# A change to a kernel

A Trainium2 kernel in raw Bass. Each change is traced through the code before it is run; then its result is given, and at the end why.

## The inputs

From the reference program:

~~~python
kernel_name = 'mk_lm_tower_d2_tok_ids768_r4_9cca65'
~~~

The reference program's inputs, by name, type and shape:

~~~text
x: int32 [4, 1024]
L0_tok_embed_matrix: float32 [50257, 192]
L0_attn_W_in: float32 [192, 384]
L0_attn_conv_w: float32 [192, 1, 3]
L0_attn_conv_b: float32 [192]
L0_attn_B: float32 [192, 8]
L0_attn_C: float32 [192, 8]
L0_attn_D: float32 [192]
L0_attn_W_out: float32 [192, 192]
L0_ffn_g1: float32 [192]
L0_ffn_b1: float32 [192]
L0_ffn_g2: float32 [192]
L0_ffn_b2: float32 [192]
L0_ffn_Wr: float32 [192]
L0_ffn_br: float32 []
L0_ffn_Wq: float32 [192, 192]
L0_ffn_bq: float32 [192]
L0_ffn_Wk: float32 [192, 192]
L0_ffn_bk: float32 [192]
L0_ffn_Wv: float32 [192, 192]
L0_ffn_bv: float32 [192]
L0_ffn_Wo: float32 [192, 192]
L0_ffn_bo: float32 [192]
L0_ffn_Wm: float32 [192, 192]
L0_ffn_bm: float32 [192]
L0_ffn_W1: float32 [192, 768]
L0_ffn_bf1: float32 [768]
L0_ffn_W2: float32 [768, 192]
L0_ffn_bf2: float32 [192]
L1_attn_w_attn: float32 [192, 576]
L1_attn_b_attn: float32 [576]
L1_attn_w_proj: float32 [192, 192]
L1_attn_b_proj: float32 [192]
L1_attn_w_mem: float32 [192, 384]
L1_attn_b_mem: float32 [384]
L1_attn_w_alpha: float32 [384, 192]
L1_attn_b_alpha: float32 [192]
L1_attn_memory_features: float32 [1, 100, 192]
L1_ffn_w1: float32 [768, 192]
L1_ffn_g1: float32 [192]
L1_ffn_w2: float32 [192, 768]
L1_ffn_g2: float32 [768]
~~~

## The kernel

This version passes the check below. Parts that the changes do not touch are left out, as marked.

~~~python
from contextlib import ExitStack
import concourse.bass as bass
from concourse import mybir
F32 = mybir.dt.float32
BF16 = mybir.dt.bfloat16
I32 = mybir.dt.int32
ALU = mybir.AluOpType
ACT = mybir.ActivationFunctionType
AX = mybir.AxisListType
P = 128
D = 192
CH = 96
NB = 4
NPAIR = NB // 2
L = 1024
T = L // P
HT = T // 2
HALF = 512
H = 12
DH = D // H
# ... lines 21 to 27 left out
NSEL = max(1, int(round(0.15 * L)))
QC = NSEL // 2
QP = 80
# ... lines 31 to 34 left out
K_PARTS = (0, 1, 0, 2, 0, 1)
KP = 6 * DH
NH = 2
TILES = 4
STEPS = 9
HEADS = 2 * H
NSTEP = HEADS * STEPS
RING = 5
RING0 = 4
KRING = 4
# ... lines 45 to 65 left out
UNIT_AT = {u: n for n, u in enumerate(ALL_UNITS)}
# ... lines 67 to 69 left out
def build(nc, A, out):
    ctx = ExitStack()
    with ctx:
        def sb(name, shape, dt=F32):
            return ctx.enter_context(nc.sbuf_tensor(name, shape, dt))
        def pb(name, shape, dt=F32):
            return ctx.enter_context(nc.psum_tensor(name, shape, dt))
        def sem(name):
            return ctx.enter_context(nc.semaphore(name))
        ident = sb("ident", [P, P])
        identb = sb("identb", [P, P], BF16)
        earlier = sb("earlier", [P, P])
# ... lines 82 to 113 left out
        ST = [pb("ST0", [P, 2 * HALF]), pb("ST1", [P, 2 * HALF])]
        S = [pb("S0", [P, HALF]), pb("S1", [P, HALF])]
        PV = pb("PV", [P, HALF])
        MT = pb("MT", [P, 2 * HALF], BF16)
# ... lines 118 to 120 left out
        ring4 = [ST[0][:, 0:HALF], ST[0][:, HALF:2 * HALF], ST[1][:, 0:HALF], ST[1][:, HALF:2 * HALF]]
# ... lines 122 to 124 left out
        E0 = Er[:, 0:RING0 * W0].rearrange("p (r n) -> p r n", r=RING0)
        junkr = Er[:, 2 * W0:2 * W0 + L]
        KS = sb("KS", [KP + 4, KRING, L], BF16)
        QS = sb("QS", [KP + 4, KRING, L], BF16)
        acc_out = sb("acc_out", [P, 2, HALF])
        acc0 = acc_out[:, :, 0:3 * 2 * QP]
# ... lines 131 to 135 left out
        nmp = sb("nmp", [P, T, 2])
        nm = sb("nm", [P, T, 2])
        nms = sb("nms", [P, 2, T, 2, 2], BF16)
# ... lines 139 to 142 left out
        slots = []
        for x in range(2):
# ... lines 145 to 149 left out
            o.X = sb("X" + nx, [P, T, D])
# ... lines 151 to 175 left out
            o.QS0 = sb("QS0" + nx, [KP + 4, H, 2 * QP], BF16)
# ... lines 177 to 203 left out
            o.R2 = [ring4[2 * x], ring4[2 * x + 1]]
            o.S = S[x][:, :]
            o.O = [PV[:, :], MTf][x]
            o.D2 = [o.O, o.S]
            o.scr_k0 = nc.dram_tensor("scr_k0" + nx, (3, D, L), BF16, kind="Internal").ap()
            o.scr_k = nc.dram_tensor("scr_k" + nx, (3, D, L), BF16, kind="Internal").ap()
            o.scr_q = nc.dram_tensor("scr_q" + nx, (3, D, L), BF16, kind="Internal").ap()
            o.scr_q0 = nc.dram_tensor("scr_q0" + nx, (3, D, 2 * QP), BF16, kind="Internal").ap()
        scr_m = nc.dram_tensor("scr_m", (3, D, MSP), BF16, kind="Internal").ap()
        slot_i = Er[:, 2560:2560 + 2 * QP].bitcast(I32).rearrange("p (a n) -> p a n", a=2)
        memt = Er[0:CH + 1, 0:2 * MS].rearrange("p (c n) -> p c n", c=2)
        memn = Er[0:MS, 256:256 + D]
        w1q = Er[:, 512:512 + 768].bitcast(BF16).rearrange("p (t d) -> p t d", t=T)
        w2q = Er[:, 1280:1280 + 768].bitcast(BF16).rearrange("p (t f) -> p t f", t=2)
        splm = Er[0:CH, 2048:2048 + 3 * MSP].bitcast(BF16).rearrange("p (a c n) -> p a c n", a=3, c=2)
# ... lines 219 to 225 stand in the diff
        s = {n: sem("s_" + n) for n in names}
        block = ctx.enter_context(nc.Block())
        ovw = out.rearrange("(q x) (a t p) d -> x a q p t d", x=2, a=2, p=P)
        def cm(w, p=CH):
            return w.rearrange("(c p) n -> p c n", p=p)
        def stack(scr, c, part):
            return scr[part, c * CH:(c + 1) * CH, :].rearrange("(h p) n -> p h n", p=DH)
# ... lines 233 to 237 left out
            return [o.spl0[:, :, m, :] for m in range(2)]
        def pieces_1(o):
            return [dst[:, :, j * HALF:(j + 1) * HALF] for dst in (o.kc, o.qc) for j in range(NH)]
        KR = ("kr0", "kr1", "kr2", "kr3")
        QR = ("qr0", "qr1", "qr2", "qr3")
# ... lines 243 to 249 stand in the diff
            def load(dst, src):
                sp.dma_start(dst, src, allow_slow_non_contiguous=True).then_inc(s["loaded"], 16)
                n[0] += 1
            load(win[:], cm(A["L0_attn_W_in"]))
            load(wout[:], cm(A["L0_attn_W_out"]))
# ... lines 255 to 277 left out
            sp.wait_ge(s["pd"], 2)
            for c in range(2):
                sp.dma_start(scr_m[:, c * CH:(c + 1) * CH, :].rearrange("a r n -> r a n"), splm[:, :, c, :]).then_inc(s["mw"], 16)
            sp.wait_ge(s["mw"], 32)
            for c in range(2):
                for j in range(6):
                    sp.dma_start(ksm[DH * j:DH * j + DH, 6 * c:6 * c + 6, :], stack(scr_m, c, K_PARTS[j])).then_inc(s["mr"], 16)
            def load_head(dst, scr, h, parts, done):
                for j in range(6):
                    sp.dma_start(dst[DH * j:DH * j + DH, h % KRING, :], scr[parts[j], h * DH:(h + 1) * DH, :]).then_inc(s[done], 16)
            def write(p, o, scr, c, src, lo, done):
                sp.wait_ge(o.s["lo"], p * 14 + lo)
                sp.dma_start(scr[:, c * CH:(c + 1) * CH, :].rearrange("a r n -> r a n"), src).then_inc(o.s[done], 16)
            def keys0(p, o, heads):
# ... lines 292 to 300 stand in the diff
                    c = h // 6
                    sp.wait_ge(o.s[("kw0", "kw1")[c]], p * 32 + 32)
                    if m < KRING:
                        sp.wait_ge(s["st0"], p * 72 + 3 * (2 * H + m - KRING + 1))
                    else:
                        sp.wait_ge(s["stile"], p * NSTEP + STEPS * (m - KRING) + 9)
                    load_head(KS, o.scr_k, h, K_PARTS, KR[h % KRING])
                    sp.wait_ge(o.s[("qw0", "qw1")[c]], p * 16 + 16)
                    load_head(QS, o.scr_q, h, Q_PARTS, QR[h % KRING])
            for p in range(NPAIR):
                for o in slots:
                    write(p, o, o.scr_k0, 0, o.spl[:, :, 0, :], 2, "kw0")
                    write(p, o, o.scr_k0, 1, o.spl[:, :, 1, :], 4, "kw1")
                    if o is a:
                        keys0(p, a, range(KRING))
                for o in slots:
                    sp.wait_ge(o.s["lo"], p * 14 + 6)
                    for c in range(2):
                        sp.dma_start(o.scr_q0[:, c * CH:(c + 1) * CH, :].rearrange("a r n -> r a n"), o.spl0[:, :, c, :]).then_inc(s["q0w"], 16)
                    sp.wait_ge(s["q0w"], p * 64 + (o.x * 32 + 32))
                    for c in range(2):
                        for j in range(6):
                            sp.dma_start(o.QS0[DH * j:DH * j + DH, 6 * c:6 * c + 6, :], stack(o.scr_q0, c, Q_PARTS[j])).then_inc(s["q0r"], 16)
                keys0(p, a, range(KRING, H))
                keys0(p, z, range(H))
                for c in range(2):
# ... lines 327 to 329 left out
                    if c == 0:
                        heads1(p, a, range(KRING))
                heads1(p, a, range(KRING, H))
                heads1(p, z, range(H))
                for half in range(2):
                    for o in slots:
                        sp.wait_ge(o.s["outs"], p * 4 + 2 * half + 2)
                        sp.dma_start(ovw[o.x, half][p], o.HS[:, HT * half:HT * half + HT, :]).then_inc(o.s["stored"], 16)
            for o in slots:
                sp.wait_ge(o.s["stored"], NPAIR * 32 + 32)
# ... lines 340 to 342 left out
        def _(g):
            k = [0]
            def link(ins):
                k[0] += 1
                ins.then_inc(s["plink"], 1)
                g.wait_ge(s["plink"], k[0])
            made = [0]
            def const(ins):
                made[0] += 1
                ins.then_inc(s["consts"], 1)
                g.wait_ge(s["consts"], made[0])
            g.dma_start(tok_i[:], A["x"].rearrange("b (t p) -> p (b t)", p=P), allow_slow_non_contiguous=True).then_inc(s["tokens"], 16)
            link(g.memset(ident[:], 0.0))
            link(g.affine_select(out=ident[:], in_=ident[:], compare_op=ALU.not_equal, fill=1.0, base=0, pattern=[[-1, P]], channel_multiplier=1))
            const(g.tensor_copy(identb[:], ident[:]))
            link(g.memset(earlier[:], 1.0))
# ... lines 359 to 365 stand in the diff
            link(g.memset(vm[:], 0.0))
            const(g.memset(vm[:, :, DH:DH + 1], 1.0))
            const(g.memset(memt[CH:CH + 1, :, :], 1.0))
            const(g.memset(splm[:, :, :, :], 0.0))
            const(g.memset(acc_mem[:], 0.0))
            for o in slots:
                const(g.memset(o.NTS[CH:CH + 1, :, :], 1.0))
                link(g.memset(o.QS0[KP:KP + 4, :, :], 0.0))
# ... lines 374 to 390 left out
                    b = 2 * p + o.x
                    g.indirect_dma_start(o.U[:, t, :], None, A["L0_tok_embed_matrix"][:],
                                         bass.IndirectOffsetOnAxis(ap=tok_i[:, b * T + t:b * T + t + 1], axis=0)).then_inc(o.s["gathered"], 16)
            g.wait_ge(s["tokens"], 16)
# ... lines 395 to 400 stand in the diff
                if p + 1 < NPAIR:
                    for o in slots:
                        g.wait_ge(o.s["evac"], p * 28 + 30)
                        gather(p + 1, o)
                for half in range(2):
                    for o in slots:
# ... lines 407 to 409 left out
                        rsqrt(o, o.rn[:, h], o.tp[:, h], RMS_EPS, h).then_inc(o.s["hrms"], 1)
        @block.tensor
        def _(pe):
            pe.wait_ge(s["consts"], NCONST)
            pe.wait_ge(s["filled"], 3)
            pe.wait_ge(s["loaded"], LOADED)
            for c in range(2):
                nc.tensor.transpose(S[0][0:CH, c * P:c * P + MS], memn[:, c * CH:(c + 1) * CH], ident[0:MS, 0:MS]).then_inc(s["pp"], 1)
            pe.wait_ge(s["pa"], 1)
            for m in range(2):
                for c in range(2):
                    r = CH + c
                    ins = nc.tensor.matmul(S[1][0:CH, m * P:m * P + MS], wmem[0:r, c, m * CH:(m + 1) * CH], memt[0:r, c, :], start=c == 0, stop=c == 1)
# ... lines 423 to 490 left out
            def outproj(p, o):
                pe.wait_ge(o.s["gated"], p * 2 + 2)
                for i in range(4):
                    if i >= 2:
                        pe.wait_ge(s["h1"], at(p, o, 4, i - 1))
# ... lines 496 to 499 left out
                    ins.then_inc(s["outproj"], 1)
            def logits(p, o):
# ... lines 502 to 506 left out
                ins.then_inc(s["logit"], 1)
                project(p, o, 0, wk, 0, o.XT, HALF, 2)
            def scores_row(p, o):
                pe.wait_ge(s["score"], at(p, o, 1, 1))
                pe.wait_ge(o.s["resid"], p * 14 + 4)
                for t in range(T):
                    ins = nc.tensor.transpose(o.ST[:, t * P:(t + 1) * P], o.sc[:, t:t + 1].to_broadcast([P, P]), ident[:])
                ins.then_inc(s["srow_turned"], 1)
                for j in range(3):
                    for t in range(T):
                        lhs = o.X[:, t, j * CH:(j + 1) * CH] if j < 2 else ones[:, 0:CH]
                        ins = nc.tensor.matmul(o.O[0:CH, 16 + j:17 + j], lhs, o.sc[:, t:t + 1], start=t == 0, stop=t == T - 1)
                ins.then_inc(s["pooled"], 1)
            def pick(p, o):
                pe.wait_ge(s["picks"], at(p, o, 2, 2))
                for c in range(2):
                    for t in range(T):
                        ins = nc.tensor.matmul(o.S[0:CH, c * 2 * QP:(c + 1) * 2 * QP], o.X[:, t, c * CH:(c + 1) * CH], o.PSEL[:, t, :],
                                               start=t == 0, stop=t == T - 1)
                ins.then_inc(s["gathersel"], 1)
            def queries0(p, o):
                pe.wait_ge(s["nts"], at(p, o, 2, 2))
                pe.wait_ge(s["srow_copied"], at(p, o, 1, 1))
# ... lines 530 to 563 stand in the diff
                    if j % 3 == 0 and j:
                        pe.wait_ge(s["acc0"], p * 4 + j // 3)
                    for kt in range(T):
                        for a in range(2):
                            h, row = 2 * j + a, a * VP + kt % 2 * VW
                            ins = nc.tensor.matmul(PV[row:row + VC, (j % 3) * 2 * QP:(j % 3 + 1) * 2 * QP], o.V[:, kt, h % H, :],
                                                   E0[:, h % RING0, kt * 2 * QP:(kt + 1) * 2 * QP], start=kt < 2, stop=kt >= T - 2)
                    ins.then_inc(s["pv0"], 2)
# ... lines 572 to 603 stand in the diff
            def context(p, o):
                pe.wait_ge(s["ctxn"], at(p, o, 3, 3))
                for c in range(2):
                    for q in range(2):
                        ins = nc.tensor.transpose(o.R2[0][0:CH, (2 * c + q) * QP:(2 * c + q + 1) * QP], o.CX[:, q, c * CH:(c + 1) * CH], ident[0:QP, 0:QP])
                ins.then_inc(s["ctxt"], 1)
                for t in range(T):
                    ins = nc.tensor.transpose(o.D2[t // HT][:, t % HT * P:(t % HT + 1) * P], o.rank[:, t:t + 1].to_broadcast([P, P]), ident[:])
                ins.then_inc(s["rank_turned"], 1)
            def attended(p, o):
                pe.wait_ge(s["ctxtc"], at(p, o, 1, 1))
                for q in range(2):
                    for c in range(2):
                        r = CH + c
                        ins = nc.tensor.matmul(o.R2[1][0:QP, q * D:(q + 1) * D], o.CXT[0:r, c, q * QP:(q + 1) * QP], wo[0:r, c, :], start=c == 0, stop=c == 1)
                ins.then_inc(s["att"], 1)
            def mix(p, o):
                pe.wait_ge(s["mixin"], at(p, o, 2, 2))
                pe.wait_ge(s["pt"], at(p, o, 1, 1))
# ... lines 623 to 660 left out
                    evacuated(p, o, 3)
                project(p, o, 6 + 4 * c, wat, D, o.XT, HALF, 2, (c,), between if c else None)
                project(p, o, 8 + 4 * c, wat, 0, o.XT, HALF, 2, (c,), between if c else None)
            def bank_free(p, what):
                n = RING_AT[what]
# ... lines 666 to 672 stand in the diff
            def unit(p, what):
                kind, h, u = what
                k = h % KRING
                if kind == "ctx":
                    pe.wait_ge(s["accout"], p * 3 * HEADS + 3 * h + u + 1)
# ... lines 678 to 685 stand in the diff
                        ins = nc.tensor.transpose(bank[:, t * P:(t + 1) * P], acc_out[:, u, t * P:(t + 1) * P], ident[:])
                elif kind == "ctxm":
                    for t in range(4):
                        ins = nc.tensor.transpose(bank[:, t * P:(t + 1) * P], acc_mem[:, t * P:(t + 1) * P], ident[:])
                elif u < 16:
                    ins = nc.tensor.matmul(bank, QS[0:KP, k, (u // 2) * P:(u // 2 + 1) * P], KS[0:KP, k, (u % 2) * HALF:(u % 2 + 1) * HALF],
                                           start=True, stop=True)
                else:
                    for t in range(4):
                        qt = 4 * (u - 16) + t
# ... lines 696 to 702 stand in the diff
                            unit(p, ("max", h, u))
                def maxrow(h):
                    if h == HEADS:
                        return
                    pe.wait_ge(s["rowmax"], base + h + 1)
                    bank = S3b[bank_free(p, ("row", h, 0))]
                    for t in range(T):
                        ins = nc.tensor.transpose(bank[KP:KP + 4, t * P:(t + 1) * P], nms[:, h % 2, t, :, :].rearrange("p a c -> p (a c)"), identb[:])
                    ins.then_inc(s["mturned"], 1)
                def scores(h, j):
                    i = h * STEPS + j
                    k = h % KRING
                    pe.wait_ge(s["exps"], p * NSTEP + i + 1)
                    if j == 0:
                        pe.wait_ge(s["mcopied"], base + h + 2)
                    if j < 8:
                        half, m = j // 4, j % 4
                        for kt in (2 * m, 2 * m + 1):
                            ins = nc.tensor.matmul(ST[i % 2][:, (kt % 2) * HALF:(kt % 2 + 1) * HALF], KS[0:KP + 4, k, kt * P:(kt + 1) * P],
                                                   QS[0:KP + 4, k, half * HALF:(half + 1) * HALF], start=True, stop=True)
                    else:
                        for half in range(NH):
                            ins = nc.tensor.matmul(ST[i % 2][0:MS, half * HALF:(half + 1) * HALF], ksm[0:KP + 4, h % H, 0:MS],
                                                   QS[0:KP + 4, k, half * HALF:(half + 1) * HALF], start=True, stop=True)
                    ins.then_inc(s["stile"], 1)
                def weigh(h, run):
                    half, first = run // 2, STEPS * h + 2 * run
                    pe.wait_ge(s["exps"], p * NSTEP + first + 4)
                    if run % 2 == 0 and (h or half):
                        pe.wait_ge(s["accout"], p * 3 * HEADS + 3 * h + half)
# ... lines 733 to 737 left out
                def weigh_memory(h):
                    i = STEPS * h + 8
                    pe.wait_ge(s["exps"], p * NSTEP + i + 3)
                    pe.wait_ge(s["accout"], p * 3 * HEADS + 3 * h + 2)
# ... lines 742 to 914 left out
        def _(act):
            A_ = nc.scalar.activation
            act.wait_ge(s["consts"], NCONST)
            act.wait_ge(s["filled"], 3)
            act.wait_ge(s["pp"], 2)
            A_(memt[0:CH, :, :], S[0][0:CH, 0:2 * P].rearrange("p (c n) -> p c n", c=2)[:, :, 0:MS], ACT.Copy).then_inc(s["pa"], 1)
            act.wait_ge(s["pp"], 3)
            A_(splm[:, 0, :, 0:MS], S[1][0:CH, 0:2 * P].rearrange("p (c n) -> p c n", c=2)[:, :, 0:MS], ACT.Copy).then_inc(a.s["hi"], 1)
            act.wait_ge(s["pp"], 4)
            A_(vm[:, :, 0:DH], ST[0][0:MS, 0:D].rearrange("p (h d) -> p h d", h=H), ACT.Copy).then_inc(s["pa"], 1)
            act.wait_ge(s["pd"], 1)
            A_(splm[:, 1, :, 0:MS], R1[:, 0, 0:2 * MSP].rearrange("p (c n) -> p c n", c=2)[:, :, 0:MS], ACT.Copy).then_inc(s["pa"], 1)
# ... lines 927 to 929 left out
            A_(wb2[:, 0:3, :], ST[0][:, 0:HALF].bitcast(BF16)[:, 0:3 * D].rearrange("p (f d) -> p f d", f=3), ACT.Copy).then_inc(a.s["evac"], 2)
            A_(wb2[:, 3:6, :], ST[0][:, HALF:2 * HALF].bitcast(BF16)[:, 0:3 * D].rearrange("p (f d) -> p f d", f=3), ACT.Copy).then_inc(z.s["evac"], 2)
            def evac(p, o, job, dst, scale=None, bias=None):
                for i in range(4):
# ... lines 934 to 938 left out
                    else:
                        ins = A_(d, o.D2[i % 2][0:CH, :], ACT.Identity, scale=cols[:, c, scale:scale + 1], bias=cols[:, c, bias:bias + 1])
                    ins.then_inc(o.s["evac"], 1)
            def cut(p, o, group, pieces, width):
                def mid(i):
                    act.wait_ge(o.s["resid"], p * 14 + i + 1)
                    A_(pieces[i - group][:, 1, :], R1[:, i % 2, 0:width], ACT.Copy).then_inc(o.s["mid"], 1)
                for i in range(group, group + len(pieces)):
                    act.wait_ge(o.s["proj"], p * 14 + i + 1)
                    A_(pieces[i - group][:, 0, :], o.R2[i % 2][0:CH, 0:width], ACT.Copy).then_inc(o.s["hi"], 1)
# ... lines 949 to 951 left out
            def vcopy(p, o, use):
                for i in range(4):
                    act.wait_ge(o.s["vproj"], p * 8 + 4 * use + i + 1)
                    A_(o.V[:, 2 * i:2 * i + 2, :, 0:DH], o.D2[i % 2][:, 0:2 * D].rearrange("p (t h d) -> p t h d", t=2, h=H), ACT.Copy).then_inc(o.s["vcopied"], 1)
            def inproj(p, o, c):
                for i in range(4):
                    n, half = 4 * c + i, i % 2
                    act.wait_ge(o.s["inproj"], p * 8 + n + 1)
                    if i < 2:
                        A_(o.XC[:, c, 2 + half * HALF:2 + (half + 1) * HALF], o.R2[n % 2][0:CH, :], ACT.Copy).then_inc(o.s["inproj_out"], 1)
                    else:
                        if c == 1:
                            act.wait_ge(o.s["gated"], p * 2 + 1)
                        A_(o.Z[:, half * HALF:(half + 1) * HALF], o.R2[n % 2][0:CH, :], ACT.Silu).then_inc(o.s["inproj_out"], 1)
            def conv(p, o, c):
# ... lines 967 to 996 stand in the diff
                        if h:
                            act.wait_ge(s["units"], p * NUNITS + UNIT_AT["ctx", h - 1, part] + 1)
                        A_(acc_out[:, part, :], PV[:, :], ACT.Copy).then_inc(s["accout"], 1)
                    else:
                        if h:
                            act.wait_ge(s["units"], p * NUNITS + UNIT_AT["ctxm", h - 1, 0] + 1)
                        A_(acc_mem[0:2 * VW, :], PV[0:2 * VW, :], ACT.Copy).then_inc(s["accout"], 1)
                def mcopy(h):
                    act.wait_ge(s["mturned"], base + h + 1)
                    A_(QS[KP:KP + 4, h % KRING, :], S3b[RING_AT["row", h, 0] % SBANKS][KP:KP + 4, :], ACT.Copy).then_inc(s["mcopied"], 1)
                mcopy(0)
                for i in range(NSTEP):
                    h, j = i // STEPS, i % STEPS
                    g = i % RING
                    act.wait_ge(s["stile"], p * NSTEP + i + 1)
                    act.wait_ge(s["pv"], p * NSTEP + i + 1)
                    if j < 8:
                        A_(E[:, g, :], ST[i % 2][:, :], ACT.Exp).then_inc(s["exps"], 1)
                    else:
                        A_(E[0:MS, g, :], ST[i % 2][0:MS, :], ACT.Exp).then_inc(s["exps"], 1)
                    if j == 6:
                        out_sums(h, 0)
                    elif j == 7 and h + 1 < HEADS:
# ... lines 1020 to 1022 left out
                out_sums(HEADS - 1, 1)
                out_sums(HEADS - 1, 2)
            def gelu(p, o, half):
                if half:
                    act.wait_ge(o.s["ffn"], p * 4 + 2)
                for f in range(FC):
                    i = half * FC + f
                    act.wait_ge(o.s["hidden"], p * 12 + i + 1)
                    A_(o.hid[:, f, :], o.R2[i % 2], ACT.Gelu).then_inc(o.s["gelu"], 1)
            def bit_gelu(p, o, t):
# ... lines 1033 to 1035 left out
                A_(o.HG[:, t % HT, :], o.ST[:, 0:F], ACT.Gelu, scale=o.gsc[:, t:t + 1]).then_inc(o.s["bgelu"], 1)
                act.wait_ge(o.s["bgelu"], p * 8 + t + 1)
                A_(junkg, o.HG[:, t % HT, :], ACT.Square, accum_out=o.ss[:, t:t + 1]).then_inc(o.s["hss"], 1)
            act.wait_ge(s["mw"], 32)
            for p in range(NPAIR):
# ... lines 1041 to 1049 left out
                for o in slots:
                    act.wait_ge(s["logit"], at(p, o, 1, 1))
                    A_(o.sc1[:], o.O[:, 0:T], ACT.Exp, scale=-1.0).then_inc(s["expz"], 1)
                    cut(p, o, 0, pieces_k0(o), HALF)
                for o in slots:
                    act.wait_ge(s["srow_turned"], at(p, o, 1, 1))
                    A_(o.srow, o.ST[:, :], ACT.Copy).then_inc(s["srow_copied"], 1)
                for o in slots:
                    act.wait_ge(s["gathersel"], at(p, o, 1, 1))
                    for c in range(2):
                        A_(o.NTS[0:CH, c, :], o.S[0:CH, c * 2 * QP:(c + 1) * 2 * QP], ACT.Identity, scale=cols[:, c, 2:3], bias=cols[:, c, 3:4]).then_inc(s["nts"], 1)
# ... lines 1061 to 1064 left out
                for o in slots:
                    act.wait_ge(s["ctxt"], at(p, o, 1, 1))
                    A_(o.CXT[0:CH, :, :], o.R2[0][0:CH, 0:4 * QP].rearrange("p (c n) -> p c n", c=2), ACT.Copy).then_inc(s["ctxtc"], 1)
                for o in slots:
                    act.wait_ge(s["att"], at(p, o, 1, 1))
                    A_(o.ATS[:, :, :], o.R2[1][0:QP, 0:2 * D].rearrange("p (q d) -> p q d", q=2), ACT.Copy).then_inc(s["atts"], 1)
# ... lines 1071 to 1089 left out
                for o in slots:
                    for i in range(4):
# ... lines 1092 to 1094 left out
                        A_(o.e2[:, i % 2, :, :], o.D2[i % 2][:, 0:2 * D].rearrange("p (t d) -> p t d", t=2), ACT.Exp, scale=-1.0).then_inc(s["alphae"], 1)
                for o in slots:
                    evac(p, o, 6, o.XT)
                for o in slots:
                    for i in range(4):
                        half, c = i // 2, i % 2
                        act.wait_ge(s["qturned"], at(p, o, 4, i + 1))
                        A_(o.XQT[:, c, half * HALF:(half + 1) * HALF], o.D2[i % 2][0:CH, :].bitcast(BF16)[:, 0:HALF], ACT.Copy).then_inc(s["qcopied"], 1)
# ... lines 1103 to 1105 left out
                for t in range(T):
                    for o in slots:
# ... lines 1108 to 1110 left out
                        A_(o.HQT[:, t % 2, :], o.S.bitcast(BF16)[:, 0:F], ACT.Copy).then_inc(o.s["hcopied"], 1)
# ... lines 1112 to 1115 left out
        def _(ve):
            v = nc.vector
            k = [0]
            def link(ins):
                k[0] += 1
                ins.then_inc(s["vlink"], 1)
                ve.wait_ge(s["vlink"], k[0])
            v.memset(nmp[:], 0.0).then_inc(s["reduced"], 2)
            v.memset(nm[:], 0.0).then_inc(s["reduced0"], 2)
            v.memset(nms[:].rearrange("p a t c d -> p (a t c d)"), 0.0).then_inc(s["mcopied"], 1)
            v.memset(rec[:, 0:2], 0.0).then_inc(s["ex0"], 4)
            v.memset(rec[:, 2:4], 0.0).then_inc(s["exps"], 2)
            v.memset(rec[:, 4:6], 0.0).then_inc(s["pv"], RING)
            v.memset(rec[:, 6:8], 0.0).then_inc(s["pv0"], RING0)
# ... lines 1130 to 1135 left out
            v.memset(KS[KP:KP + 2, :, :], 1.0).then_inc(s["filled"], 1)
            link(v.memset(ksm[KP:KP + 4, :, :], 1.0))
            v.memset(ksm[KP:KP + 2, :, :], 0.0).then_inc(s["filled"], 1)
            ve.wait_ge(s["filled"], 3)
            ve.wait_ge(s["consts"], NCONST)
            ve.wait_ge(s["loaded"], LOADED)
# ... lines 1142 to 1152 left out
            v.tensor_reduce(wsum[0:CH, 1:2], w2, AX.XY, ALU.add, apply_absolute_value=True).then_inc(s["pd"], 1)
# ... lines 1154 to 1211 left out
            def rank_tokens(p, o):
                ve.wait_ge(s["srow_copied"], at(p, o, 1, 1))
# ... lines 1214 to 1220 left out
                v.tensor_tensor(o.rank[:], o.rank[:], o.cnt[:, 2, :], ALU.add).then_inc(s["picks"], 1)
                ve.wait_ge(s["picks"], at(p, o, 2, 1))
                v.tensor_scalar(o.notsel[:], o.rank[:], float(NSEL), None, ALU.is_ge)
                for t in range(T):
                    ins = v.tensor_scalar(o.PSEL[:, t, :], slot[:].rearrange("p a n -> p (a n)"), o.rank[:, t:t + 1], None, ALU.is_equal)
                ins.then_inc(s["picks"], 1)
# ... lines 1227 to 1240 left out
            def chain(base, h, rows, tiles, kinds):
                if h > 0:
                    ve.wait_ge(s["rowmax"], base + h)
                link(v.tensor_reduce(nm[0:rows, 0:tiles, 0:1], nmp[0:rows, 0:tiles, :], AX.X, ALU.max, negate=True))
                link(v.tensor_copy(nms[0:rows, h % 2, 0:tiles, 0:kinds, 0], nm[0:rows, 0:tiles, 0:kinds]))
# ... lines 1246 to 1252 stand in the diff
                    link(v.tensor_reduce(o.sum0[:, 8 * r:8 * r + 8, :], src.rearrange("p n (a d) -> p n d a", a=2)[:, :, 0:VC, :], AX.X, ALU.add))
                    link(v.reciprocal(o.rec0[:, 8 * r:8 * r + 8], o.sum0[:, 8 * r:8 * r + 8, DH]))
                    for n in range(4 * r, 4 * r + 4):
                        g, j, q = n // 6, n // 2 % 3, n % 2
# ... lines 1257 to 1273 stand in the diff
                ve.wait_ge(s["rank_turned"], at(p, o, 1, 1))
                for q in range(2):
                    for j in range(2):
                        ins = v.tensor_scalar(o.PT[0:QC, q, j * HALF:(j + 1) * HALF], o.D2[j][0:QC, :], rowslot[0:QC, q:q + 1], None, ALU.is_equal)
                ins.then_inc(s["pt"], 1)
# ... lines 1279 to 1288 left out
                stats(p, o, o.U)
            def add(o, i, done):
                v.tensor_tensor(o.HS[:, 2 * i:2 * i + 2, :], o.D2[i % 2][:, 0:2 * D].rearrange("p (t d) -> p t d", t=2), o.HS[:, 2 * i:2 * i + 2, :], ALU.add).then_inc(done, 1)
            def ffn(p, o, half):
                for i in (2 * half, 2 * half + 1):
# ... lines 1294 to 1300 stand in the diff
                o = slots[h // H]
                cols_h = slice((h % H) * DH, (h % H + 1) * DH)
                ve.wait_ge(s["units"], p * NUNITS + n + 1)
                if kind == "ctx":
                    if h or u:
                        last = UNIT_AT["ctx", h - 1 + u, 1 - u]
                        ve.wait_ge(s["reduced"], p * NUNITS + last + 3)
                    src = bank.rearrange("p (t a d) -> p t d a", t=4, a=TILES)
                    link(v.tensor_reduce(vsum, src[:, :, 0:VC, :], AX.X, ALU.add))
                    link(v.reciprocal(rec[:, 0:4], vsum[:, :, DH]))
                    v.tensor_tensor(o.U[:, 4 * u:4 * u + 4, cols_h], vsum[:, :, 0:DH], rec[:, 0:4].unsqueeze(2).to_broadcast([P, 4, DH]), ALU.mult).then_inc(s["reduced"], 1)
                elif kind == "ctxm":
# ... lines 1313 to 1315 left out
                    dst = o.X[:, :, cols_h].rearrange("p (a t) d -> p t a d", a=NH)
                    inv = rec[:, 4:12].rearrange("p (t a) -> p t a", t=4)
                    link(v.reciprocal(inv, src[:, :, :, DH]))
                    v.tensor_tensor(dst, src[:, :, :, 0:DH], inv.unsqueeze(3).to_broadcast([P, 4, NH, DH]), ALU.mult).then_inc(s["reduced"], 1)
                elif u < 16:
                    v.tensor_reduce(nmp[:, u // 2, u % 2:u % 2 + 1], bank, AX.X, ALU.max).then_inc(s["reduced"], 1)
                else:
                    j = 4 * (u - 16)
                    if j == 0:
                        ve.wait_ge(s["rowmax"], base + h)
                    v.tensor_reduce(nm[:, j:j + 4, 1], bank[:, 0:4 * MSP].rearrange("p (t n) -> p t n", t=4)[:, :, 0:MS], AX.X, ALU.max,
                                    negate=True).then_inc(s["reduced"], 1)
                if kind == "max" and u == SCORE_UNITS - 1:
                    ve.wait_ge(s["reduced"], p * NUNITS + n + 3)
                    ve.wait_ge(s["mturned"], base + max(h - 1, 0))
# ... lines 1331 to 1345 left out
            def quantise(p, o):
# ... lines 1347 to 1355 left out
                for t in range(T):
                    link(v.tensor_scalar(o.X[:, t, :], o.X[:, t, :], o.qsc[:, t:t + 1], MAGIC, ALU.mult, ALU.add))
                    v.tensor_scalar(o.XQ[:, t, :], o.X[:, t, :], MAGIC, None, ALU.subtract).then_inc(s["quant"], 1)
# ... lines 1359 to 1362 left out
            def scales(p, o, half):
                h = slice(HT * half, HT * half + HT)
                ve.wait_ge(o.s["hrms"], p * 2 + half + 1)
# ... lines 1366 to 1381 left out
            for p in range(NPAIR):
# ... lines 1383 to 1392 left out
                for o in slots:
                    ve.wait_ge(o.s["stored"], p * 32 + 32)
                    for i in range(4):
                        ve.wait_ge(s["outproj"], at(p, o, 4, i + 1))
                        v.tensor_tensor(o.HS[:, 2 * i:2 * i + 2, :], o.D2[i % 2][:, 0:2 * D].rearrange("p (t d) -> p t d", t=2), o.U[:, 2 * i:2 * i + 2, :], ALU.add).then_inc(s["h1"], 1)
                    ve.wait_ge(s["h1"], at(p, o, 4, 4))
# ... lines 1399 to 1401 left out
                for o in slots:
                    ve.wait_ge(s["expz"], at(p, o, 1, 1))
                    link(v.tensor_scalar(o.sc1[:], o.sc1[:], 1.0, None, ALU.add))
                    v.reciprocal(o.sc[:], o.sc1[:]).then_inc(s["score"], 1)
                    ve.wait_ge(s["score"], at(p, o, 1, 1))
# ... lines 1407 to 1489 left out
~~~

## The check

Each version is built for the chip and then run in the instruction-level simulator with its race detector on. The run must end, and the outputs must be finite and agree with the reference within bounds. A version can fail by a data race, a semaphore race, a deadlock, NaN or inf, wrong values, a read of memory that it has not written, or a refusal by the build. The simulator fills memory that was never written with NaN and refuses most reads of bytes that still belong to an earlier tile. The race detector takes semaphore waits and drains, with what follows from them, as order. Queue order serves between TensorE's matmuls and transposes, except in the row-tile case below; on another engine it does not order a compute instruction's write after an earlier compute instruction's read, whatever the distance. It also counts as data races, when nothing orders them, two engines on one PSUM bank and 32-partition quadrant, reads included; two matmuls from different row tiles of one tiling mode into one bank and quadrant; and two Pool instructions in which different Q7 cores both read or both write the same 16 partitions, the cores being counted from each operand's start partition. A wait on an engine's compute instruction covers its earlier compute instructions. Most reads of SBUF or PSUM bytes last written under another tensor's name are refused, padding included.

## Change 1, to the kernel above

~~~diff
--- before.py
+++ after.py
@@ -219,7 +219,7 @@
         wmem = slots[0].XT
         w1 = slots[0].X[:, 0:FC, :]
         w2 = slots[0].R[0:CH, 0:2 * F].rearrange("p (t f) -> p t f", t=2)
-        names = """loaded consts tokens outproj h1 logit expz score srow_turned srow_copied picks rank_turned pt gathersel nts
+        names = """qones loaded consts tokens outproj h1 logit expz score srow_turned srow_copied picks rank_turned pt gathersel nts
             units0 reduced0 units reduced rowmax mturned mcopied acc0 ctxr accout st0 ex0 pv0 ctxn ctxt ctxtc att atts
             pooled mixin mixed merged stile exps pv alpha alphae fusedx fproj h3 quant qturned qcopied
             vlink plink filled pp pa pd kr0 kr1 kr2 kr3 qr0 qr1 qr2 qr3 q0w q0r mw mr""".split()
@@ -243,7 +243,16 @@
         loads = []
         a, z = slots
         SUMS0 = [[MTf, MTf, MTf], [z.R2[0], z.R2[1], z.S]]
-        SUMS0_AT = (13, 14, 15)
+        GROUP = 4
+        GROUPS = HEADS // GROUP
+        REST = 2 * QP - P
+        MAXIMA0 = 2 * GROUP + 2
+        ROWS = GROUPS + HEADS
+        SUMS0_AT = {2: 0, 5: 1, 7: 2}
+        KG = [KS, QS]
+        KGR = [KR, QR]
+        LOADS0 = HEADS // (2 * KRING)
+        LOADS = LOADS0 + HEADS // KRING
         @block.sync
         def _(sp):
             n = [0]
@@ -292,9 +301,10 @@
                 for h in heads:
                     m = o.x * H + h
                     sp.wait_ge(o.s["kw0" if h < 6 else "kw1"], p * 32 + 16)
-                    if m >= KRING:
-                        sp.wait_ge(s["st0"], p * 72 + 3 * (m - KRING + 1))
-                    load_head(KS, o.scr_k0, h, K_PARTS, KR[h % KRING])
+                    if m >= 2 * GROUP:
+                        sp.wait_ge(s["st0"], p * 72 + 3 * (m - 2 * GROUP + 1))
+                    g = m // GROUP
+                    load_head(KG[g % 2], o.scr_k0, h, K_PARTS, KGR[g % 2][h % KRING])
             def heads1(p, o, heads):
                 for h in heads:
                     m = o.x * H + h
@@ -359,7 +369,7 @@
             const(g.affine_select(out=earlier[:], in_=earlier[:], compare_op=ALU.is_gt, fill=0.0, base=0, pattern=[[-1, P]], channel_multiplier=1))
             const(g.memset(ones[:], 1.0))
             const(g.memset(neghalf[:], -0.5))
-            link(g.iota(slot_i, pattern=[[QC, 2], [1, QP]], base=0, channel_multiplier=0))
+            link(g.iota(slot_i, pattern=[[QP, 2], [1, QP]], base=0, channel_multiplier=0))
             const(g.tensor_copy(slot[:], slot_i))
             link(g.iota(rowslot_i[:], pattern=[[QC, 2]], base=0, channel_multiplier=1))
             const(g.tensor_copy(rowslot[:], rowslot_i[:]))
@@ -395,6 +405,12 @@
             for o in slots:
                 gather(0, o)
             for p in range(NPAIR):
+                if p:
+                    g.wait_ge(s["stile"], p * NSTEP)
+                    for o in slots:
+                        g.wait_ge(o.s["hrms"], p * 2)
+                g.memset(QS[KP:KP + 2, :, :], 1.0).then_inc(s["qones"], 1)
+                g.wait_ge(s["qones"], p + 1)
                 for n in range(5):
                     for o in slots:
                         inverse_deviation(p, o, n, {1: LN_EPS, 4: RMS_EPS}.get(n))
@@ -530,34 +546,44 @@
                 project(p, o, 4, wq, 0, o.NTS, 2 * QP, 1)
                 values(p, o, 0, wv, 0)
             def selected(p):
-                base = p * 48
-                def units0(h, us):
+                base = p * ROWS
+                def unit0(g, x):
+                    if g == GROUPS:
+                        return
+                    o, n = slots[g * GROUP // H], MAXIMA0 * g + x
+                    half = x % 2
+                    keys = KG[g % 2][0:KP, :, half * HALF:(half + 1) * HALF]
+                    if x == 0:
+                        for r in range(GROUP):
+                            pe.wait_ge(s[KGR[g % 2][r]], 96 * (LOADS * p + g // 2 + 1))
+                        if g * GROUP % H == 0:
+                            pe.wait_ge(s["q0r"], p * 384 + (o.x * 192 + 192))
+                    pe.wait_ge(s["reduced0"], p * MAXIMA0 * GROUPS + n + 1)
+                    if x < 2 * GROUP:
+                        ins = nc.tensor.matmul(S[n % 2][:, :], o.QS0[0:KP, (g * GROUP + x // 2) % H, 0:P], keys[:, x // 2, :], start=True, stop=True)
+                    else:
+                        for r in range(GROUP):
+                            ins = nc.tensor.matmul(S[n % 2][r * REST:(r + 1) * REST, :], o.QS0[0:KP, (g * GROUP + r) % H, P:2 * QP], keys[:, r, :], start=True, stop=True)
+                    ins.then_inc(s["units0"], 1)
+                def maxrow0(g):
+                    if g == GROUPS:
+                        return
+                    pe.wait_ge(s["rowmax"], base + g + 1)
+                    pe.wait_ge(s["mcopied"], base + g + 1)
+                    for i in range(GROUP + 1):
+                        ins = nc.tensor.transpose(MT[KP:KP + 2, i * P:(i + 1) * P], nms[:, g % 2, i, 0, :], identb[:])
+                    ins.then_inc(s["mturned"], 1)
+                def exps0(n):
+                    h, i = n // 3, n % 3
+                    g = h // GROUP
                     o = slots[h // H]
-                    for u in us:
-                        n = 4 * h + u
-                        if u == 0:
-                            pe.wait_ge(s[KR[h % KRING]], 96 * (4 * H // KRING * p + h // KRING + 1))
-                            if h % H == 0:
-                                pe.wait_ge(s["q0r"], p * 384 + (o.x * 192 + 192))
-                        pe.wait_ge(s["reduced0"], p * 96 + n + 1)
-                        nc.tensor.matmul(S[n % 2][0:QP, :], o.QS0[0:KP, h % H, (u // 2) * QP:(u // 2 + 1) * QP],
-                                         KS[0:KP, h % KRING, (u % 2) * HALF:(u % 2 + 1) * HALF], start=True, stop=True).then_inc(s["units0"], 1)
-                def maxrow0(h):
-                    pe.wait_ge(s["rowmax"], base + h + 1)
-                    pe.wait_ge(s["mcopied"], base + h + 1)
-                    for q in range(2):
-                        ins = nc.tensor.transpose(MT[KP:KP + 2, q * QP:(q + 1) * QP], nms[0:QP, h % 2, q, 0, :], identb[0:QP, 0:QP])
-                    ins.then_inc(s["mturned"], 1)
-                def exps0(h):
-                    o = slots[h // H]
-                    pe.wait_ge(s["mcopied"], base + h + 2)
-                    for i in range(3):
-                        n = 3 * h + i
-                        pe.wait_ge(s["ex0"], p * 72 + n + 1)
-                        for kt in range(3 * i, min(3 * i + 3, T)):
-                            ins = nc.tensor.matmul(ring4[n % 4][:, (kt - 3 * i) * 2 * QP:(kt - 3 * i + 1) * 2 * QP], KS[0:KP + 2, h % KRING, kt * P:(kt + 1) * P],
-                                                   o.QS0[0:KP + 2, h % H, :], start=True, stop=True)
-                        ins.then_inc(s["st0"], 1)
+                    if n % (3 * GROUP) == 0:
+                        pe.wait_ge(s["mcopied"], base + g + 2)
+                    pe.wait_ge(s["ex0"], p * 72 + n + 1)
+                    for kt in range(3 * i, min(3 * i + 3, T)):
+                        ins = nc.tensor.matmul(ring4[n % 4][:, (kt - 3 * i) * 2 * QP:(kt - 3 * i + 1) * 2 * QP], KG[g % 2][0:KP + 2, h % KRING, kt * P:(kt + 1) * P],
+                                               o.QS0[0:KP + 2, h % H, :], start=True, stop=True)
+                    ins.then_inc(s["st0"], 1)
                 def pv0(j):
                     o = slots[j // 6]
                     pe.wait_ge(s["ex0"], p * 72 + 6 * j + 6 + 4)
@@ -572,32 +598,49 @@
                 def turn_sums(o, r):
                     pe.wait_ge(s["acc0"], p * 4 + 2 * o.x + 2)
                     if o is z:
-                        pe.wait_ge(s["reduced0"], p * 96 + 96 + 2)
+                        pe.wait_ge(s["reduced0"], p * MAXIMA0 * GROUPS + MAXIMA0 * GROUPS + 2)
                     elif r:
                         pe.wait_ge(s["ctxn"], p * 6 + r)
                     for n in range(4 * r, 4 * r + 4):
                         g, j, q = n // 6, n // 2 % 3, n % 2
-                        ins = nc.tensor.transpose(SUMS0[o.x][r][0:QP, n % 4 * P:(n % 4 + 1) * P], acc0[:, g, j * 2 * QP + q * QP:j * 2 * QP + (q + 1) * QP], ident[:])
+                        ins = nc.tensor.transpose(SUMS0[o.x][r][0:QP, n % 4 * P:(n % 4 + 1) * P], acc0[:, g, j * 2 * QP + q * QC:j * 2 * QP + q * QC + QP], ident[:])
                     ins.then_inc(s["ctxr"], 1)
+                def maxima0(g, x0, x1):
+                    for x in range(x0, x1):
+                        unit0(g, x)
+                        if g == GROUPS - 1 and x in SUMS0_AT:
+                            turn_sums(a, SUMS0_AT[x])
                 for q in slots:
                     pe.wait_ge(q.s["vcopied"], p * 8 + 4)
                     pe.wait_ge(q.s["resid"], p * 14 + 6)
-                units0(0, range(4))
-                units0(1, range(2))
+                maxima0(0, 0, MAXIMA0)
                 maxrow0(0)
-                units0(1, range(2, 4))
-                for h in range(HEADS):
-                    exps0(h)
-                    if h + 2 < HEADS:
-                        units0(h + 2, range(2))
-                    if h + 1 < HEADS:
-                        maxrow0(h + 1)
-                    if h + 2 < HEADS:
-                        units0(h + 2, range(2, 4))
-                    if h >= 2 and h % 2 == 0:
-                        pv0(h // 2 - 1)
-                    if h in SUMS0_AT:
-                        turn_sums(a, SUMS0_AT.index(h))
+                pe.wait_ge(s["qones"], p + 1)
+                for g in range(GROUPS):
+                    n = 3 * GROUP * g
+                    maxima0(g + 1, 0, 3)
+                    exps0(n)
+                    exps0(n + 1)
+                    maxima0(g + 1, 3, 4)
+                    exps0(n + 2)
+                    exps0(n + 3)
+                    maxima0(g + 1, 4, 5)
+                    if g:
+                        pv0(2 * g - 1)
+                    maxima0(g + 1, 5, 6)
+                    exps0(n + 4)
+                    exps0(n + 5)
+                    maxima0(g + 1, 6, 7)
+                    exps0(n + 6)
+                    exps0(n + 7)
+                    maxima0(g + 1, 7, 8)
+                    exps0(n + 8)
+                    exps0(n + 9)
+                    maxima0(g + 1, 8, 10)
+                    exps0(n + 10)
+                    exps0(n + 11)
+                    pv0(2 * g)
+                    maxrow0(g + 1)
                 pv0(H - 1)
                 for r in range(3):
                     turn_sums(z, r)
@@ -666,7 +709,7 @@
                 if n >= SBANKS:
                     last = RING_JOBS[n - SBANKS]
                     if last[0] == "row":
-                        pe.wait_ge(s["mcopied"], p * 48 + HEADS + last[1] + 2)
+                        pe.wait_ge(s["mcopied"], p * ROWS + GROUPS + last[1] + 2)
                     else:
                         pe.wait_ge(s["reduced"], p * NUNITS + UNIT_AT[last] + 3)
                 return n % SBANKS
@@ -678,8 +721,8 @@
                 elif kind == "ctxm":
                     pe.wait_ge(s["accout"], p * 3 * HEADS + 3 * h + 3)
                 elif u == 0:
-                    pe.wait_ge(s[KR[k]], 96 * (4 * H // KRING * p + (HEADS + h) // KRING + 1))
-                    pe.wait_ge(s[QR[k]], 96 * (2 * H // KRING * p + h // KRING + 1))
+                    pe.wait_ge(s[KR[k]], 96 * (LOADS * p + LOADS0 + h // KRING + 1))
+                    pe.wait_ge(s[QR[k]], 96 * (LOADS * p + LOADS0 + h // KRING + 1))
                 bank = S3[bank_free(p, what)]
                 if kind == "ctx":
                     for t in range(4):
@@ -696,7 +739,7 @@
                         ins = nc.tensor.matmul(bank[:, t * MSP:t * MSP + MS], QS[0:KP, k, qt * P:(qt + 1) * P], ksm[0:KP, h % H, 0:MS], start=True, stop=True)
                 ins.then_inc(s["units"], 1)
             def attention(p):
-                base = p * 48 + HEADS
+                base = p * ROWS + GROUPS
                 def maxima(h, u0, u1):
                     if h < HEADS:
                         for u in range(u0, u1):
@@ -967,30 +1010,31 @@
                 act.wait_ge(o.s["conv"], p * 2 + c + 1)
                 A_(o.Y1, o.Y1, ACT.Silu).then_inc(o.s["silu"], 1)
             def selected(p):
-                base = p * 48
-                def mcopy0(h):
-                    act.wait_ge(s["mturned"], base + h + 1)
-                    A_(slots[h // H].QS0[KP:KP + 2, h % H, :], MT[KP:KP + 2, 0:2 * QP], ACT.Copy).then_inc(s["mcopied"], 1)
+                base = p * ROWS
+                def mcopy0(g):
+                    act.wait_ge(s["mturned"], base + g + 1)
+                    rows = slots[g * GROUP // H].QS0[KP:KP + 2, g * GROUP % H:g * GROUP % H + GROUP, :]
+                    A_(rows[:, :, 0:P], MT[KP:KP + 2, 0:GROUP * P].rearrange("p (h n) -> p h n", h=GROUP), ACT.Copy)
+                    A_(rows[:, :, P:2 * QP], MT[KP:KP + 2, GROUP * P:(GROUP + 1) * P].rearrange("p (h n) -> p h n", h=GROUP), ACT.Copy).then_inc(s["mcopied"], 1)
                 def sums0(g):
                     act.wait_ge(s["pv0"], p * HEADS + (g + 1) * H // 2 + RING0)
                     if g >= 2:
                         act.wait_ge(s["ctxr"], p * 6 + 3)
                     A_(acc0[:, g % 2, :], PV[:, 0:3 * 2 * QP], ACT.Copy).then_inc(s["acc0"], 1)
                 mcopy0(0)
-                for h in range(HEADS):
-                    for i in range(3):
-                        n = 3 * h + i
-                        w = (3 if i < 2 else 2) * 2 * QP
-                        act.wait_ge(s["st0"], p * 72 + n + 1)
-                        act.wait_ge(s["pv0"], p * HEADS + h + 1)
-                        A_(E0[:, h % RING0, i * 6 * QP:i * 6 * QP + w], ring4[n % 4][:, 0:w], ACT.Exp, scale=float(DH) ** -0.5).then_inc(s["ex0"], 1)
-                    if h + 1 < HEADS:
-                        mcopy0(h + 1)
-                    if h % 6 == 0 and h:
-                        sums0(h // 6 - 1)
+                for n in range(3 * HEADS):
+                    h, i = n // 3, n % 3
+                    w = (3 if i < 2 else 2) * 2 * QP
+                    act.wait_ge(s["st0"], p * 72 + n + 1)
+                    act.wait_ge(s["pv0"], p * HEADS + h + 1)
+                    A_(E0[:, h % RING0, i * 6 * QP:i * 6 * QP + w], ring4[n % 4][:, 0:w], ACT.Exp, scale=float(DH) ** -0.5).then_inc(s["ex0"], 1)
+                    if n % 12 == 11 and n + 1 < 3 * HEADS:
+                        mcopy0(n // 12 + 1)
+                    if n % 18 == 5 and n >= 18:
+                        sums0(n // 18 - 1)
                 sums0(3)
             def attention(p):
-                base = p * 48 + HEADS
+                base = p * ROWS + GROUPS
                 def out_sums(h, part):
                     act.wait_ge(s["pv"], p * NSTEP + RING + STEPS * h + (4, 8, 9)[part])
                     if part < 2:
@@ -1246,7 +1290,7 @@
                 v.tensor_tensor(nms[0:rows, h % 2, 0:tiles, 0:kinds, 1], nm[0:rows, 0:tiles, 0:kinds], nms[0:rows, h % 2, 0:tiles, 0:kinds, 0],
                                 ALU.subtract).then_inc(s["rowmax"], 1)
             def selected(p):
-                base = p * 48
+                base = p * ROWS
                 def divide(o, r):
                     ve.wait_ge(s["ctxr"], p * 6 + 3 * o.x + r + 1)
                     src = SUMS0[o.x][r][0:QP, :].rearrange("p (n d) -> p n d", d=VP)
@@ -1257,17 +1301,17 @@
                         dst = o.CX[:, q, :].rearrange("p (g j a d) -> p g j a d", g=2, j=3, a=2)[:, g, j, :, :]
                         ins = v.tensor_tensor(dst, o.sum0[:, 2 * n:2 * n + 2, 0:DH], o.rec0[:, 2 * n:2 * n + 2].unsqueeze(2).to_broadcast([QP, 2, DH]), ALU.mult)
                     ins.then_inc(s["ctxn"], 1)
-                for h in range(HEADS):
-                    for u in range(4):
-                        n = 4 * h + u
-                        ve.wait_ge(s["units0"], p * 96 + n + 1)
-                        v.tensor_reduce(nmp[0:QP, u // 2, u % 2:u % 2 + 1], S[n % 2][0:QP, :], AX.X, ALU.max).then_inc(s["reduced0"], 1)
-                    ve.wait_ge(s["reduced0"], p * 96 + 4 * h + 6)
-                    if h >= 2:
-                        ve.wait_ge(s["mturned"], base + h - 1)
-                    chain(base, h, QP, 2, 1)
-                    if h - 2 in SUMS0_AT:
-                        divide(a, SUMS0_AT.index(h - 2))
+                for g in range(GROUPS):
+                    for x in range(MAXIMA0):
+                        n = MAXIMA0 * g + x
+                        ve.wait_ge(s["units0"], p * MAXIMA0 * GROUPS + n + 1)
+                        v.tensor_reduce(nmp[:, x // 2, x % 2:x % 2 + 1], S[n % 2][:, :], AX.X, ALU.max).then_inc(s["reduced0"], 1)
+                        if g == GROUPS - 1 and x in SUMS0_AT:
+                            divide(a, SUMS0_AT[x])
+                    ve.wait_ge(s["reduced0"], p * MAXIMA0 * GROUPS + MAXIMA0 * g + MAXIMA0 + 2)
+                    if g >= 2:
+                        ve.wait_ge(s["mturned"], base + g - 1)
+                    chain(base, g, P, GROUP + 1, 1)
                 for r in range(3):
                     divide(z, r)
             def pick_rows(p, o):
@@ -1294,7 +1338,7 @@
                     ve.wait_ge(o.s["ffn"], p * 4 + i + 1)
                     add(o, i, o.s["h2"])
             def unit(p, what):
-                base = p * 48 + HEADS
+                base = p * ROWS + GROUPS
                 n = UNIT_AT[what]
                 kind, h, u = what
                 bank = S3[RING_AT[what] % SBANKS]
~~~

### Trace

1. Hunks in order.
 - `names` gains `qones`.
 - Constants: GROUP=4, GROUPS=6, REST=160-128=32, MAXIMA0=10, ROWS=30, LOADS0=3, LOADS=9, `SUMS0_AT={2:0,5:1,7:2}`, `KG=[KS,QS]`.
 - `keys0`: keys alternate KS/QS per group of four heads, with a new `st0` wait.
 - `slot_i` pattern steps QP, not QC.
 - Pool: a memset of `QS[KP:KP+2]` per pair, with waits on `stile`, `hrms`, `qones`.
 - PE `selected`: `unit0` on S banks over 128 partitions, `maxrow0` into MT, `exps0` by index, `turn_sums` column offset, new loop.
 - `bank_free`, `unit`, `attention`: new bases and KR/QR counts.
 - ACT `selected`: two-part `mcopy0`, flat exp loop.
 - DVE `selected`: ten reductions per group, chain over 128 rows and 5 tiles.

2. Selection columns. NSEL=154, QC=77. Old columns held ranks 0..79 and 77..156; new ones hold 0..159. `turn_sums` now reads `j*160+q*77` for 80 columns: q=0 gives ranks 0..79, q=1 gives 77..156, the old row layout. The top end is 320+77+80=477, below 480. `rowslot` still steps QC, so `PT[0:QC,q]` matches. Printed readers of `slot` end in PSEL, then NTS, whose printed use is the projections. Closed.

3. Maxima geometry. For x<8, head 4g+x//2 and half x%2: lhsT `QS0[0:96,·,0:128]`, output `S[n%2]` [128,512], one bank. For x=8,9, four matmuls write partitions 32r..32r+31 from 32 columns. These are different column tiles of one row tile, starting at 0/32/64/96, each with start=True in its own quadrant. The Trainium skill's PSUM page says `first_mm` clears only the quadrants written, so they do not disturb each other. Reductions fill `nmp[:, 0..4, 0..1]`; nmp has 8 tiles. Chain writes `nms[:, g%2, 0:5, 0, :]`.
 Transposes write `MT[96:98, i*128...]`, 640 of 1024 bf16 columns. `mcopy0` reads 0:512 as (4,128) into columns 0:128 and 512:640 as (4,32) into 128:160. Column 32r+c of tile 4 is head r, query 128+c. Correct.

4. Do S and nmp handshakes hold? `reduced0` starts at 2. Unit n waits for p*60+n+1, so reduction n-2 is done. Chain waits for p*60+10g+12, i.e. 10(g+1) reductions. nms[g%2] is rewritten after `mturned >= base+g-1`, i.e. maxrow0(g-2). The next group's nmp writes follow chain's linked reduce. S quadrant 3 is newly used at entry; `vcopied >= p*8+4` and `resid >= p*14+6` cover the earlier ACT and DVE readers. Closed.

5. `mcopied` starts at 1. maxrow0(g) waits base+g+1, so mcopy0(g-1) has read MT. exps0(12g) waits base+g+2, i.e. mcopy0(g); the wait on the second ACT copy covers the first. Totals for `mcopied`, `mturned`, `rowmax`: 6+24=30=ROWS per pair. Attention's base p*30+6 and `bank_free` agree.

6. Key loads. KS takes groups 0,2,4 and QS takes 1,3,5: three loads per slot each, then six in attention, nine in all. The wait 96*(9p+g//2+1) fits, and attention's 96*(9p+3+h//4+1) fits. Head m>=8 waits for `st0` of head m-8, the last user of that slot, and the maxima using it came earlier on PE. heads1 with m<4 waits for head 20+m: this covers QS (group 5) and KS (group 4). For m=4..7 at p=1 no `st0` wait exists, but SP has passed `lo` of pair 1, which follows PE projections queued after attention(0). These DMAs touch rows 0..95 only, whose readers were PE. Is a count met by a later load? Every reload follows a PE instruction issued after PE's wait on the previous one. Closed.

7. Rows 96,97 of QS as keys. KS has 1.0 from DVE; QS gets 1.0 from Pool, then attention's `mcopy` overwrites them. At p=1 Pool waits `stile >= 216`, all score matmuls of pair 0. The last mcopy preceded those through `mcopied`. The new writes are awaited by PE at `qones >= p+1` before exps0. Attention's mcopy follows `mturned` of a transpose that PE issued after all exps0, so the ones are not overwritten early.
 Pool neighbours: a memset starting at partition 96 uses core 0, counted from the start, while a 128-partition instruction uses core 6 there. Before it, `hrms >= 2` for both slots covers the last rsqrt; after it, `qones` is awaited. At p=0 the constants wait one by one. Could Pool block? Its p=0 work is already issued and stile 216 needs nothing from its p=1 work. Closed.

8. PE/ACT order. exps0(n) needs exp n-4 (`ex0` starts at 4). ACT head h needs PV of head h-4 (`pv0` starts at 4). For heads 4g,4g+1 that is pv0(2g-2), issued at the end of group g-1. For 4g+2,4g+3 it is pv0(2g-1), issued after exps0(12g+3) and before the scores those exps read. pv0(2g-1) needs 12g exps, all with scores issued.
 Group transition: ACT at n=11 calls mcopy0(1); PE after exps0(11) issues pv0(0), maxrow0(1). pv0(0) needs 6 exps; maxrow0(1) needs mcopied base+2 from mcopy0(0). Moves on.

9. Sums. `n%18==5, n>=18` gives n=23,41,59. sums0(0) at 23 follows mcopy0(2) and needs pv0>=10, i.e. j=2, issued at the end of g=1; maxrow0(2) follows it. pv0(3) at g=2 needs acc0>=1: reached. sums0(1) at 41 needs j=5, issued after exps0(39). pv0(6), end of g=3, gets acc0>=2. sums0(2) at 59 needs j=8 and ctxr>=3; both are issued in g=4. pv0(9) in g=5 gets acc0>=3. sums0(3) follows j=11. No cycle.

10. Slot a's turns occur in group 5's maxima, during PE's g=4. x=2: PE unit then turn 0 (acc0>=2 from ACT n=41, whose scores are issued); DVE reduces x=2, then divides. x=5 waits ctxn>=1, x=7 waits ctxn>=2; DVE has the same positions. Bank check: the turns write MTf partitions 0..79, quadrants 0..2; maxrow0 and mcopy0 use partitions 96,97, quadrant 3. Could ACT's mcopy0(4) meet a turn in one bank? Different quadrants, which the skill's PSUM page says is not a collision. z's turns wait for reduced0>=p*60+62, so z.S is drained. Later full-height writes to MTf follow mcopy0(5), since exps0(60) waited for it.

11. Names and legality. `a` in PE `maxima0` is build's slot; only `pv0` rebinds it, locally. The transpose with M=2 at partition 96 keeps its old form. One more semaphore; the full count cannot be formed. Any stale base in omitted lines cannot be seen.

12. No fault was found in data, counts or order. The riskiest new access is QS rows 96,97, shared by Pool, PE and ACT; `g.wait_ge(s["stile"], p * NSTEP)` and PE's `qones` wait close it. The forecast is a pass, with residual risk in unseen uses of the selected columns.

Verdict before the run: it passes the check (chance of passing: 85 in 100).

### Result

The version passed the check.

## Why change 1 passed

A near version failed with a data race:

~~~text
RaceCondition: Serialization hazard (Pool instruction with Q7 core 6 writing SBUF partitions 96-111 then Pool instruction with Q7 core 0 writing SBUF partitions 96-111): the earlier instruction is Pool instruction #113 and engine Pool is only synchronized with Pool instructions through #112 when the current instruction issues; two Q7 cores both reading, or both writing, the same 16 SBUF partitions at the same time can corrupt data and hang the Pool engine (seen on trn2 hardware). Make the Pool engine wait for the earlier instruction's completion before it issues the current one.
Earlier instruction:
[cut]
~~~

From that version to this one:

~~~diff
--- before.py
+++ after.py
@@ -408,4 +408,6 @@
                 if p:
                     g.wait_ge(s["stile"], p * NSTEP)
+                    for o in slots:
+                        g.wait_ge(o.s["hrms"], p * 2)
                 g.memset(QS[KP:KP + 2, :, :], 1.0).then_inc(s["qones"], 1)
                 g.wait_ge(s["qones"], p + 1)
~~~

The easiest place to break was the new Pool write at pair 1, `g.memset(QS[KP:KP + 2, :, :], 1.0)`. It starts at partition 96, and its Q7 cores are counted from that start, so core 0 writes partitions 96-111. A Pool instruction spanning 128 partitions from start 0 writes them with core 6. The rule comes from the check and the message: two cores writing the same 16 partitions need a wait between the instructions. The skill's GPSIMD page adds that consecutive Pool instructions are no barrier between cores.

The near version waited only for `stile` at 216. That covers pair 0's score matmuls, and through `mcopied` the ACT writes of those QS rows, but not Pool's own later work. Its message names core 6, then core 0, with Pool synchronised only through #112 while #113 was outstanding. The earlier instruction is cut; likely it is the last `rsqrt(...)` of pair 0, the nearest printed Pool compute.

Each slot's `hrms` rises once per half, so it stands at 2 after pair 0. `g.wait_ge(o.s["hrms"], p * 2)` for both slots at p=1 therefore waits for those last instructions. After the memset, `g.wait_ge(s["qones"], p + 1)` holds the next Pool instruction, and PE's `qones` wait guards the first read.

The trace in hindsight. The forecast was right. Step 7 decided it: it named core 0 against core 6 at partition 96 and closed the pair with `hrms` >= 2 for both slots, the wait the near version lacks. Recounting gives 60 reductions, 30 `mcopied` steps and nine loads per slot per pair, and `sums0` at n=23, 41 and 59, as written. Step 12 lists the `stile` and `qones` waits as closing the QS rows; the `hrms` wait closing the core hazard stands only in step 7. The result settles, for the simulator, step 11's open semaphore total and stale bases in left-out lines, and step 2's unseen uses of the selected columns. Step 7 rested partly on the left-out body of `rsqrt`. No chip run is shown.

To carry over. When a Pool write starting at a partition other than 0 is added, count the Q7 cores from each operand's start and compare with the Pool instructions before and after it that no wait separates from it, round the loop as well. A wait on another engine's semaphore does not cover Pool's own last instruction unless that engine had waited for it before the increment, directly or through another engine's wait.
